# A change to a kernel

A Trainium2 kernel in raw Bass. Each change is traced through the code before it is run; then its result is given, and at the end why.

## The inputs

From the reference program:

~~~python
kernel_name = 'mk_flamingo_gated_d1_seqx_r4_92af99'
~~~

The reference program's inputs, by name, type and shape:

~~~text
x: float32 [4, 512, 512]
ctx_2048: float32 [4, 512, 512]
g_xattn: float32 [1]
g_ffn: float32 [1]
L0_xattn_Wq: float32 [512, 512]
L0_xattn_bq: float32 [512]
L0_xattn_Wk: float32 [512, 512]
L0_xattn_bk: float32 [512]
L0_xattn_Wv: float32 [512, 512]
L0_xattn_bv: float32 [512]
L0_xattn_Wo: float32 [512, 512]
L0_xattn_bo: float32 [512]
L0_ffn_weight: float32 [512, 512]
L0_ffn_scale_weight: float32 [512]
L0_ffn_bias: float32 [512]
~~~

## The kernel

This version passes the check below. Parts that the changes do not touch are left out, as marked.

~~~python
from contextlib import ExitStack
import concourse.bass as bass
from concourse import mybir
F32 = mybir.dt.float32
F32R = mybir.dt.float32r
ALU = mybir.AluOpType
ACT = mybir.ActivationFunctionType
AXIS_X = mybir.AxisListType.X
P = 128
B, S, D = 4, 512, 512
H, HD = 16, 32
KC = D // P
QH = P // HD
TILES = 2
TOK = TILES * P
CHUNKS = B * S // TOK
PER_B = S // TOK
OCT = 8
OCTS = P // OCT
PAIRS = OCT // 2
HT = H * TILES
BANK = 512
GROUPS = QH
GT = TOK // GROUPS
ROUNDS_A_BANK = BANK // (2 * GROUPS * H)
POOL_OCTS = 6
LAST_POOL_OCTS = 8
EPS = 1e-5
HI, LO = 0, 1
DMA = 16
MOVES = GROUPS * QH
WARM = (12, 6, 0, 2, 4, 3)
def reached(engine, semaphore, value):
    if not (isinstance(value, int) and value <= 0):
        engine.wait_ge(semaphore, value)
def gated_attention_kernel(nc, x, ctx_t, g_attn, g_ffn, wq_t, bq, wk_t, bk, wv_t, bv, wo_t, bo,
                           wf_t, scale, bf, v_scratch, out):
    stack = ExitStack()
    with stack:
        def sb(name, shape, dt=F32):
            return stack.enter_context(nc.sbuf_tensor(name, shape, dt))
        def psum(name, banks=1):
            return stack.enter_context(nc.psum_tensor(name, [P, banks * BANK], F32))
        def sem(name):
            return stack.enter_context(nc.semaphore(name))
        weights = {n: sb(f"{n}_parts", [P, 2, KC, D], F32R) for n in ("wv", "wq", "wk", "wo", "wf")}
        ident = sb("ident", [P, P])
        same_token = sb("same_token", [P, OCT])
        bq_col, bk_col = sb("bq_col", [P, KC]), sb("bk_col", [P, KC])
# ... lines 50 to 54 left out
        x_norm = sb("x_norm", [P, TILES, D])
# ... lines 56 to 59 left out
        rstd = [sb(f"rstd{i}", [P, TILES]) for i in (1, 2)]
        ctx_raw = sb("ctx_raw", [P, KC, TOK])
        ctx_parts = sb("ctx_parts", [P, 2, KC, TOK], F32R)
        xa_parts = sb("xa_parts", [P, 2, KC, TOK], F32R)
        x2_parts = sb("x2_parts", [P, 2, KC, TOK], F32R)
        q_t, k_t = sb("q_t", [P, GROUPS, KC, GT]), sb("k_t", [P, GROUPS, KC, GT])
        v_or_norm = sb("v_or_norm", [P, TILES, D])
        v_rows = x2_norm = v_or_norm
        q_pad = sb("q_pad", [P, GROUPS, QH, KC, GT])
# ... lines 69 to 79 left out
        attn_t = late[:, 0].rearrange("p (k n) -> p k n", k=KC)
# ... lines 81 to 89 left out
        biases_in, bv_in, consts_in = sem("biases_in"), sem("bv_in"), sem("consts_in")
        x_in, res_in, ctx_in = sem("x_in"), sem("res_in"), sem("ctx_in")
        q_moved, k_moved, k_laid = sem("q_moved"), sem("k_moved"), sem("k_laid")
        q_saved = sem("q_saved")
        k_saved = sem("k_saved")
        v_saved, v_in = sem("v_saved"), sem("v_in")
        y_saved = [sem(f"y_saved{t}") for t in range(TILES)]
        sp_passed, dve_passed = sem("sp_passed"), sem("dve_passed")
        zeroed, consts_made, gates_done, rows_scaled = (
            sem("zeroed"), sem("consts_made"), sem("gates_done"), sem("rows_scaled"))
        ctx0_lo = sem("ctx0_lo")
        w_scaled, w_hi, w_lo = sem("w_scaled"), sem("w_hi"), sem("w_lo")
        v_mm, q_mm, k_mm, o_mm, f_mm = (sem(n) for n in ("v_mm", "q_mm", "k_mm", "o_mm", "f_mm"))
        score_mm, attn_mm, x1_turned, x2_turned = (
            sem(n) for n in ("score_mm", "attn_mm", "x1_turned", "x2_turned"))
        v_out, q_out, k_out, o_out, f_out, a_out = (
            sem(n) for n in ("v_out", "q_out", "k_out", "o_out", "f_out", "a_out"))
        x1_hi, x1_lo, x2_hi, x2_lo, ctx_hi, ctx_lo, at_hi, at_lo = (
            sem(n) for n in ("x1_hi", "x1_lo", "x2_hi", "x2_lo", "ctx_hi", "ctx_lo", "at_hi", "at_lo"))
# ... lines 109 to 117 left out
        q_scratch = nc.dram_tensor("q_scratch", (P, KC * TOK), F32, kind="Internal").ap()
        k_scratch = nc.dram_tensor("k_scratch", (P, KC * TOK), F32, kind="Internal").ap()
        x_rows = x.rearrange("b s d -> (b s) d")
        out_rows = out.rearrange("b s d -> (b s) d")
        def tiles_of(rows, c):
            return rows[bass.ds(c * TOK, TOK), :].rearrange("(t p) n -> p t n", p=P)
        def by_rows(w):
            return w.rearrange("(k p) n -> p k n", p=P)
        W_ORDER = [("wk", wk_t, 0, (0, P, D // 2)), ("wq", wq_t, 1, (0, D // 2)), ("wv", wv_t, 2, (0, D // 2)),
                   ("wo", wo_t, 0, (0, D // 2)), ("wf", wf_t, 2, (0, D // 2))]
        WK, WQ, WV, WO, WF = range(len(W_ORDER))
        def piece(w, n, j):
            starts = (*W_ORDER[n][3], D)
            return w[:, :, starts[j]:starts[j + 1]]
        def pieces_to(n, j):
            return sum(len(W_ORDER[m][3]) for m in range(n)) + j + 1
# ... lines 134 to 142 left out
        def exists(c):
            return not isinstance(c, int) or 0 <= c < CHUNKS
        def first(c):
            return isinstance(c, int) and c == 0
        def final(c):
            return isinstance(c, int) and c == CHUNKS - 1
        def pool_octs(c):
            return LAST_POOL_OCTS if final(c) else POOL_OCTS
        def late_f(c):
            return isinstance(c, int) and c == CHUNKS - 3
        @block.sync
        def _(sp):
            def load_x(c):
                reached(sp, x1_turned, TILES * c)
                sp.sem_inc(sp_passed, 1)
                sp.dma_start(x_norm[:], tiles_of(x_rows, c)).then_inc(x_in, DMA)
# ... lines 159 to 161 left out
                sp.dma_start(x_res[:], tiles_of(x_rows, c)).then_inc(res_in, DMA)
            def load_ctx(c):
                reached(sp, ctx_lo, c)
                if isinstance(c, int) and c == 1:
                    sp.wait_ge(ctx0_lo, 1)
                sp.sem_inc(sp_passed, 1)
                sp.dma_start(ctx_raw[:], ctx_t[:, bass.ds(c * TOK, TOK)].rearrange(
                    "(k p) n -> p k n", p=P)).then_inc(ctx_in, DMA)
            def save_q(c):
                sp.wait_ge(q_out, KC * (c + 1))
                reached(sp, q_moved, DMA * GROUPS * c)
                sp.sem_inc(sp_passed, 1)
                sp.dma_start(q_scratch[:], q_t[:].rearrange("p t m n -> p (t m n)")).then_inc(q_saved, DMA)
            def load_q(c):
                sp.wait_ge(q_saved, DMA * (c + 1))
                sp.sem_inc(sp_passed, 1)
                reached(sp, score_mm, 2 * c)
                for t in range(GROUPS):
                    sp.dma_start(q_pad[HD * t:HD * (t + 1), t].rearrange("p q m n -> p q (m n)"),
                                 q_scratch[:].rearrange("(q d) (t x) -> t d q x", q=QH, t=GROUPS)[t]
                                 ).then_inc(q_moved, DMA)
            def save_k(c):
                sp.wait_ge(k_out, KC * (c + 1))
                reached(sp, k_moved, DMA * GROUPS * c)
                sp.sem_inc(sp_passed, 1)
                sp.dma_start(k_scratch[:], k_t[:].rearrange("p t m n -> p (t m n)")).then_inc(k_saved, DMA)
            def load_k(c):
                sp.wait_ge(k_saved, DMA * (c + 1))
                sp.sem_inc(sp_passed, 1)
                reached(sp, k_laid, c)
                for t in range(GROUPS):
                    sp.dma_start(k_rows[HD * t:HD * (t + 1)].rearrange("p q m n -> p q (m n)"),
                                 k_scratch[:].rearrange("(q d) (t x) -> t d q x", q=QH, t=GROUPS)[t]
                                 ).then_inc(k_moved, DMA)
            def save_v(c):
                sp.wait_ge(v_out, TILES * (c + 1))
                sp.sem_inc(sp_passed, 1)
                sp.dma_start(tiles_of(v_scratch, c), v_rows[:]).then_inc(v_saved, DMA)
            def load_v(c):
                sp.wait_ge(v_saved, DMA * (c + 1))
                reached(sp, attn_mm, 2 * c)
                sp.sem_inc(sp_passed, 1)
                sp.dma_start(v_keys[:], v_scratch[bass.ds(c * TOK, TOK), :].rearrange(
                    "(o t) (g d) -> (t g) o d", t=OCT, d=HD)).then_inc(v_in, DMA)
# ... lines 206 to 213 left out
            def load_w(n, j):
                _, w, slot, _ = W_ORDER[n]
                for m in range(n):
                    if W_ORDER[m][2] == slot:
                        sp.wait_ge(w_lo, pieces_to(m, len(W_ORDER[m][3]) - 1))
                sp.dma_start(piece(w_raw[slot], n, j), piece(by_rows(w), n, j)).then_inc(w_in[n, j], DMA)
            load_ctx(0)
            load_w(WK, 0)
            load_w(WK, 1)
            load_x(0)
            load_w(WK, 2)
            for col, dram in ((bk_col, bk), (bq_col, bq)):
                sp.dma_start(col[:], dram).then_inc(biases_in, DMA)
            for n in (WQ, WV):
                for j in range(2):
                    load_w(n, j)
            sp.dma_start(bv_row[:], bv.partition_broadcast(P)).then_inc(bv_in, DMA)
            load_x(1)
            load_ctx(1)
            load_w(WO, 0)
            load_w(WO, 1)
            save_k(0)
            load_k(0)
            save_q(0)
            sp.wait_ge(zeroed, 1)
            load_q(0)
            save_v(0)
            load_w(WF, 0)
            load_w(WF, 1)
            sp.dma_start(scale_row[:], scale.partition_broadcast(P)).then_inc(consts_in, DMA)
            for n_gate, dram in enumerate((g_attn, g_ffn)):
                sp.dma_start(gates[:, n_gate:n_gate + 1], dram.partition_broadcast(P)).then_inc(consts_in, DMA)
            for row, dram in ((bo_row, bo), (bf_row, bf)):
                sp.dma_start(row[:], dram.partition_broadcast(P)).then_inc(consts_in, DMA)
            load_v(0)
            load_x(2)
            def sync_step(i):
                if late_f(i - 2):
# ... lines 252 to 254 left out
                if exists(i + 2):
                    load_ctx(i + 2)
                if exists(i + 1):
                    save_k(i + 1)
                    load_k(i + 1)
                    save_q(i + 1)
                    load_q(i + 1)
                if exists(i + 1):
# ... lines 263 to 274 left out
        def _(pe):
            def bank_free(user, c, b):
                if user in ("v", "o", "f"):
                    pe.wait_ge({"v": v_out, "o": o_out, "f": f_out}[user], TILES * c + b + 1)
                elif user:
                    pe.wait_ge({"q": q_out, "k": k_out}[user], KC * c + 2 * (b + 1))
            def product(dst, left, right, low_ready=None):
                terms = [(k, a, b) for a, b in ((HI, HI), (HI, LO), (LO, HI)) for k in range(KC)]
                for n, (k, a, b) in enumerate(terms):
                    if low_ready and (k, a) == (0, LO):
                        low_ready()
                    last = pe.matmul(dst, left(a, k), right(b, k), start=(n == 0), stop=(n == len(terms) - 1))
                return last
            def rows_layer(parts, w, done, high_ready, low_ready=None, halves=False):
                for t in range(TILES):
                    high_ready(t)
                    for n, (bank, cols) in enumerate(
                            last_tile if halves and t == TILES - 1 else ((acc[t], slice(0, D)),)):
                        product(bank[:, cols], lambda a, k: parts[:, a, k, P * t:P * (t + 1)],
                                lambda b, k: weights[w][:, b, k, cols],
                                (lambda: low_ready(t)) if low_ready and n == 0 else None).then_inc(done, 1)
            def cols_layer(w, parts, done, prev, prev_c, w_new=None, between=None):
                for b in range(2):
                    bank_free(prev, prev_c, b)
                    for m in (2 * b, 2 * b + 1):
                        if between and m == 2:
                            between()
                        if w_new is not None and P * m in W_ORDER[w_new][3]:
                            pe.wait_ge(w_lo, pieces_to(w_new, W_ORDER[w_new][3].index(P * m)))
                        last = product(acc[b][:, TOK * (m % 2):TOK * (m % 2 + 1)],
                                       lambda a, k: weights[w][:, a, k, P * m:P * (m + 1)],
                                       lambda c, k: parts[:, c, k, :])
                    last.then_inc(done, 1)
            def turn(src, done, t):
                for k in range(KC):
                    last = pe.transpose(turn_ps[t][:, P * k:P * (k + 1)], src[:, t, P * k:P * (k + 1)], ident[:])
                last.then_inc(done, 1)
            def turn_x1(c, prev):
                for t in range(TILES):
                    pe.wait_ge(n_done[0], TILES * c + t + 1)
                    prev(t)
                    turn(x_norm, x1_turned, t)
            def turn_x2(c, prev, tiles=range(TILES)):
                for t in tiles:
                    pe.wait_ge(n_done[1], TILES * c + t + 1)
                    prev(t)
                    turn(x2_norm, x2_turned, t)
            def x1_read(c):
                return lambda t: pe.wait_ge(x1_lo, TILES * c + t + 1)
            def x2_read(c):
                return lambda t: pe.wait_ge(x2_lo, TILES * c + t + 1)
            def v_layer(c):
                rows_layer(ctx_parts, "wv", v_mm, lambda t: bank_free("q", c, t))
            def q_layer(c, w_new=None):
                pe.wait_ge(x1_lo, TILES * (c + 1))
                cols_layer("wq", xa_parts, q_mm, "k", c, w_new)
            def k_layer(c, prev, prev_c, w_new=None, between=None):
                pe.wait_ge(ctx_lo, c + 1)
                cols_layer("wk", ctx_parts, k_mm, prev, prev_c, w_new, between)
            def o_layer(c, prev, prev_c):
                def high_ready(t):
                    pe.wait_ge(at_hi, TILES * c + t + 1)
                    bank_free(prev, prev_c, t)
                rows_layer(xa_parts, "wo", o_mm, high_ready, lambda t: pe.wait_ge(at_lo, TILES * c + t + 1))
            def f_layer(c, prev, prev_c, in_tile_0=None):
                def high_ready(t):
                    pe.wait_ge(x2_hi, TILES * c + t + 1)
                    bank_free(prev, prev_c, t)
                def low_ready(t):
                    if in_tile_0 and t == 0:
                        in_tile_0()
                    pe.wait_ge(x2_lo, TILES * c + t + 1)
                rows_layer(x2_parts, "wf", f_mm, high_ready, low_ready, halves=final(c))
# ... lines 348 to 375 left out
            def keep_clock(count):
                for _ in range(count):
                    pe.matmul(score_ps[0][:, :P], ident[:], ident[:], start=True, stop=True)
            pe.wait_ge(consts_made, 1)
            keep_clock(WARM[0])
            pe.wait_ge(ctx0_lo, 1)
            k_layer(0, None, 0, w_new=WK, between=lambda: turn_x1(0, lambda t: None))
            q_layer(0, w_new=WQ)
            pe.wait_ge(w_lo, pieces_to(WV, 1))
            v_layer(0)
            turn_x1(1, x1_read(0))
            keep_clock(WARM[1])
            def tensor_step(i):
                if exists(i):
                    score(i)
                if late_f(i - 2):
                    f_layer(i - 2, "v", i)
                if exists(i - 1):
                    if not exists(i - 2):
                        pe.wait_ge(w_lo, pieces_to(WO, 1))
                    o_layer(i - 1, *(("f", i - 2) if exists(i - 2) else ("v", i)))
                if exists(i + 1):
                    k_layer(i + 1, *(("o", i - 1) if exists(i - 1) else ("v", i)))
                    q_layer(i + 1)
                if exists(i):
                    attend(i)
                if exists(i + 1):
                    if exists(i - 1):
                        turn_x2(i - 1, x1_read(i + 1))
                    v_layer(i + 1)
                    if exists(i - 1) and not late_f(i - 1):
                        if not exists(i - 2):
                            pe.wait_ge(w_lo, pieces_to(WF, 1))
                        f_layer(i - 1, "v", i + 1)
                else:
                    keep_clock(WARM[2 * (i - CHUNKS) + 4])
                    turn_x2(i - 1, x2_read(i - 2), (0,))
                    keep_clock(WARM[2 * (i - CHUNKS) + 5])
                    f_layer(i - 1, "o", i - 1, lambda: turn_x2(i - 1, x2_read(i - 2), (1,)))
                if exists(i + 2):
                    turn_x1(i + 2, x2_read(i - 1) if exists(i - 1) else x1_read(i + 1))
            steps(pe, tensor_step)
        @block.scalar
        def _(act):
            def high(dst, src):
                return nc.scalar.activation(dst, src, ACT.Identity)
            def turned_hi(parts, ready, done, c, free):
                for t in range(TILES):
                    act.wait_ge(ready, TILES * c + t + 1)
                    free()
                    high(parts[:, HI, :, P * t:P * (t + 1)],
                         turn_ps[t][:].rearrange("p (k n) -> p k n", k=KC)).then_inc(done, 1)
            def x1_high(c):
                def free():
                    if exists(c - 2):
                        act.wait_ge(o_mm, TILES * (c - 1))
                    else:
                        reached(act, q_mm, 2 * c)
                turned_hi(xa_parts, x1_turned, x1_hi, c, free)
            def x2_high(c):
                turned_hi(x2_parts, x2_turned, x2_hi, c, lambda: reached(act, f_mm, TILES * c))
            def ctx_high(c):
                act.wait_ge(ctx_in, DMA * (c + 1))
                reached(act, v_mm, 2 * c)
                high(ctx_parts[:, HI], ctx_raw[:]).then_inc(ctx_hi, 1)
            def exp(c):
                act.wait_ge(s_sub, c + 1)
                nc.scalar.activation(probs[:], probs[:], ACT.Exp).then_inc(s_exp, 1)
            def cols_bias(c, dst, bias, ready, taken, each, done):
                reached(act, taken, each * c)
                for m in range(KC):
                    if m % 2 == 0:
                        act.wait_ge(ready, 2 * c + m // 2 + 1)
                    nc.scalar.activation(
                        dst[:, :, m, :],
                        acc[m // 2][:, TOK * (m % 2):TOK * (m % 2 + 1)].rearrange("p (t n) -> p t n", t=GROUPS),
                        ACT.Identity, bias=bias[:, m:m + 1]).then_inc(done, 1)
            def q_bias(c):
                cols_bias(c, q_t, bq_col, q_mm, q_saved, DMA, q_out)
            def k_bias(c):
                cols_bias(c, k_t, bk_col, k_mm, k_saved, DMA, k_out)
            def lay_keys(c):
                act.wait_ge(k_moved, DMA * GROUPS * (c + 1))
                reached(act, score_mm, 2 * c)
                nc.scalar.activation(k_keys[:].rearrange("p n (m q) -> p n m q", q=QH),
                                     k_rows[:].rearrange("p q m n -> p n m q"), ACT.Identity).then_inc(k_laid, 1)
            def attn_copy(c, tile):
                if tile == 0:
                    act.wait_ge(attn_mm, 2 * (c + 1))
                    reached(act, at_lo, TILES * c)
                    if first(c):
                        act.wait_ge(w_lo, pieces_to(WF, 1))
                for t in range(tile * GROUPS // TILES, (tile + 1) * GROUPS // TILES):
                    for q in range(QH):
                        nc.scalar.activation(
                            attn_t[HD * q:HD * (q + 1), :, GT * t:GT * (t + 1)]
                            .rearrange("p m (o e) -> p m o e", e=OCT),
                            attn_ps[HD * t:HD * (t + 1), :].rearrange(
                                "p (o q m e) -> p q m o e", q=QH, m=KC, e=OCT)[:, q], ACT.Identity).then_inc(a_out, 1)
            def attn_high(c, tile):
                if tile == 0:
                    act.wait_ge(q_mm, 2 * (c + 2) if exists(c + 1) else 2 * CHUNKS)
                act.wait_ge(a_out, MOVES * c + MOVES // TILES * (tile + 1))
                high(xa_parts[:, HI, :, P * tile:P * (tile + 1)],
                     attn_t[:, :, P * tile:P * (tile + 1)]).then_inc(at_hi, 1)
            def w_high(n, j):
                name, _, slot, _ = W_ORDER[n]
                if n == WF:
                    act.wait_ge(w_scaled, j + 1)
                else:
                    act.wait_ge(w_in[n, j], DMA)
                high(piece(weights[name][:, HI], n, j), piece(w_raw[slot], n, j)).then_inc(w_hi, 1)
            ctx_high(0)
            for n, j in ((WK, 0), (WK, 1), (WK, 2), (WQ, 0), (WQ, 1)):
                w_high(n, j)
            x1_high(0)
            act.wait_ge(biases_in, 2 * DMA)
            k_bias(0)
            w_high(WV, 0)
            w_high(WV, 1)
            q_bias(0)
            w_high(WO, 0)
            w_high(WO, 1)
            ctx_high(1)
            x1_high(1)
            lay_keys(0)
            def scalar_step(i):
                if exists(i):
                    exp(i)
                if exists(i + 1):
                    if not first(i):
                        x1_high(i + 1)
                    k_bias(i + 1)
                if first(i):
                    act.wait_ge(consts_in, 5 * DMA)
                    nc.scalar.activation(tanh_g[:], gates[:], ACT.Tanh).then_inc(gates_done, 1)
                if exists(i + 1):
                    q_bias(i + 1)
                if first(i):
                    w_high(WF, 0)
                    w_high(WF, 1)
                if exists(i):
                    attn_copy(i, 0)
                if exists(i - 1):
                    x2_high(i - 1)
                if exists(i):
                    attn_copy(i, 1)
                if exists(i + 1):
                    lay_keys(i + 1)
                if exists(i):
                    attn_high(i, 0)
                    attn_high(i, 1)
                if exists(i + 2):
                    ctx_high(i + 2)
            steps(act, scalar_step)
        @block.vector
        def _(dve):
            def low(dst, src, hi):
                return nc.vector.tensor_tensor(dst, src, hi.bitcast(F32), ALU.subtract)
            def turned_lo(parts, hi_done, done, c, tiles=range(TILES)):
                for t in tiles:
                    dve.wait_ge(hi_done, TILES * c + t + 1)
                    n = slice(P * t, P * (t + 1))
                    low(parts[:, LO, :, n], turn_ps[t][:].rearrange("p (k n) -> p k n", k=KC),
                        parts[:, HI, :, n]).then_inc(done, 1)
# ... lines 541 to 556 left out
            def norm_stats(which, src, c, tiles=(0, 1)):
                for t in tiles:
                    row_stats(which, src, c, t)
                variance(which, c, tiles)
            def norm_apply(which, src, dst, c, tiles=(0, 1)):
                dve.wait_ge(n_rstd[which], TILES * c + tiles[-1] + 1)
                for t in tiles:
                    nc.vector.tensor_scalar(dst[:, t, :], src[:, t, :], moments[which][:, t, 0:1],
                                            rstd[which][:, t:t + 1], ALU.subtract, ALU.mult
                                            ).then_inc(n_done[which], 1)
            def second_stats(c, t):
                norm_stats(1, x2, c, (t,))
# ... lines 569 to 577 left out
            def w_low(n, j):
                name, _, slot, _ = W_ORDER[n]
                dve.wait_ge(w_hi, pieces_to(n, j))
                low(piece(weights[name][:, LO], n, j), piece(w_raw[slot], n, j),
                    piece(weights[name][:, HI], n, j)).then_inc(w_lo, 1)
            def v_bias(c, t):
                dve.wait_ge(v_mm, TILES * c + t + 1)
                if exists(c - 2):
                    dve.wait_ge(x2_turned, TILES * (c - 1))
                else:
                    reached(dve, v_saved, DMA * c)
                nc.vector.tensor_tensor(v_rows[:, t, :], acc[t][:], bv_row[:], ALU.add).then_inc(v_out, 1)
# ... lines 590 to 596 left out
            def own(token):
                return turned[:, :, token, token, :]
# ... lines 599 to 619 left out
            def spread_first(c):
                dve.wait_ge(s_back, c + 1)
                reached(dve, attn_mm, 2 * c)
                n = OCTS - pool_octs(c)
                nc.vector.tensor_tensor(
                    spread[:, :n].rearrange("p o h t -> p (o h) t"),
                    probs_t[:, :n].rearrange("p o h -> p (o h)").unsqueeze(2).broadcast_to([P, n * HT, OCT]),
                    same_token[:].unsqueeze(1).broadcast_to([P, n * HT, OCT]), ALU.mult).then_inc(spread_dve, 1)
            def attn_low(c, t):
                dve.wait_ge(at_hi, TILES * c + t + 1)
                n = slice(P * t, P * (t + 1))
                low(xa_parts[:, LO, :, n], attn_t[:, :, n], xa_parts[:, HI, :, n]).then_inc(at_lo, 1)
            def f_residual(c, t):
                dve.wait_ge(x2_biased, TILES * c + t + 1)
                for n, (bank, cols) in enumerate(
                        last_tile if final(c) and t == TILES - 1 else ((acc[t], slice(0, D)),)):
                    dve.wait_ge(f_mm, TILES * c + t + n + 1)
                    nc.vector.scalar_tensor_tensor(x2[:, t, cols], bank[:, cols], tanh_g[:, 1:2], x2[:, t, cols],
                                                   ALU.mult, ALU.add).then_inc(f_out, 1)
            def o_residual(c, t):
                reached(dve, y_saved[t], DMA * c)
                dve.wait_ge(o_mm, TILES * c + t + 1)
                dve.wait_ge(res_biased, TILES * c + t + 1)
                nc.vector.scalar_tensor_tensor(x2[:, t, :], acc[t][:], tanh_g[:, 0:1], x_res[:, t, :],
                                               ALU.mult, ALU.add).then_inc(o_out, 1)
            dve.wait_ge(ctx_hi, 1)
            low(ctx_parts[:, LO, :KC // 2], ctx_raw[:, :KC // 2], ctx_parts[:, HI, :KC // 2]).then_inc(ctx0_lo, 1)
            w_low(WK, 0)
            w_low(WK, 1)
            norm_stats(0, x_norm, 0)
            norm_apply(0, x_norm, x_norm, 0)
            w_low(WK, 2)
            w_low(WQ, 0)
            turned_lo(xa_parts, x1_hi, x1_lo, 0)
            w_low(WQ, 1)
            w_low(WV, 0)
            w_low(WV, 1)
            norm_stats(0, x_norm, 1)
            norm_apply(0, x_norm, x_norm, 1)
            dve.wait_ge(bv_in, DMA)
            v_bias(0, 0)
            w_low(WO, 0)
            w_low(WO, 1)
            v_bias(0, 1)
            turned_lo(xa_parts, x1_hi, x1_lo, 1)
            def vector_step(i):
                if final(i - 1):
                    return last_step(i)
                scores_turn(i)
                if first(i - 1):
                    o_residual(i - 1, 0)
                softmax_a(i)
                if final(i):
                    return last_softmax_step(i)
                if first(i - 1):
                    o_residual(i - 1, 1)
                elif exists(i - 1):
                    o_residual(i - 1, 0)
                softmax_b(i)
                if exists(i - 1) and not first(i - 1):
                    o_residual(i - 1, 1)
                if exists(i + 1) and not first(i):
                    turned_lo(xa_parts, x1_hi, x1_lo, i + 1)
                spread_first(i)
                if first(i):
                    dve.wait_ge(consts_in, 5 * DMA)
                    scale_w(0)
                    scale_w(1)
# ... lines 688 to 742 left out
        def _(pool):
            def root(which, c, first=0, count=TILES):
                t = slice(first, first + count)
                pool.wait_ge(n_eps[which], TILES * c + first + count)
                nc.gpsimd.tensor_tensor(rstd[which][:, t], var_eps[which][:, t], minus_half[:, t],
                                        ALU.pow).then_inc(n_rstd[which], count)
            def ctx_low(c, first_k=0):
                pool.wait_ge(ctx_hi, c + 1)
                k = slice(first_k, KC)
                nc.gpsimd.tensor_tensor(ctx_parts[:, LO, k], ctx_raw[:, k], ctx_parts[:, HI, k].bitcast(F32),
                                        ALU.subtract).then_inc(ctx_lo, 1)
            def res_bias(c):
                pool.wait_ge(res_in, DMA * (c + 1))
                for t in range(TILES):
                    nc.gpsimd.tensor_tensor(x_res[:, t, :], x_res[:, t, :], bo_row[:], ALU.add
                                            ).then_inc(res_biased, 1)
# ... lines 759 to 782 left out
            pool.wait_ge(made, 4)
            nc.gpsimd.affine_select(out=same_token[:], in_=same_token[:], compare_op=ALU.is_ge, fill=0.0,
                                    base=H - 1, pattern=[[H, OCT]], channel_multiplier=-1).then_inc(consts_made, 1)
            ctx_low(0, KC // 2)
            root(0, 0)
            nc.gpsimd.memset(q_pad[:], 0.0).then_inc(zeroed, 1)
            root(0, 1)
            ctx_low(1)
            pool.wait_ge(w_lo, pieces_to(WO, 1))
# ... lines 792 to 809 left out
def kernel(**inputs):
# ... lines 811 to 815 left out
    def cols(v):
        return v.reshape(KC, P).T
# ... lines 818 to 830 left out
    args = [nc.dram_tensor(k, v.shape, _mybir.dt.from_np(v.dtype), kind="ExternalInput").ap()
            for k, v in arrays.items()]
    args.append(nc.dram_tensor("v_scratch", (B * S, D), _mybir.dt.float32, kind="Internal").ap())
    args.append(nc.dram_tensor("out", (B, S, D), _mybir.dt.float32, kind="ExternalOutput").ap())
# ... lines 835 to 838 left out
~~~

## The check

Each version is built for the chip and then run in the instruction-level simulator with its race detector on. The run must end, and the outputs must be finite and agree with the reference within bounds. A version can fail by a data race, a semaphore race, a deadlock, NaN or inf, wrong values, a read of memory that it has not written, or a refusal by the build. The simulator fills memory that was never written with NaN and refuses most reads of bytes that still belong to an earlier tile.

## Change 1, to the kernel above

~~~diff
--- before.py
+++ after.py
@@ -29,7 +29,7 @@
 HI, LO = 0, 1
 DMA = 16
 MOVES = GROUPS * QH
-WARM = (12, 6, 0, 2, 4, 3)
+WARM = (12, 0, 2, 4, 3)
 def reached(engine, semaphore, value):
     if not (isinstance(value, int) and value <= 0):
         engine.wait_ge(semaphore, value)
@@ -60,7 +60,8 @@
         rstd = [sb(f"rstd{i}", [P, TILES]) for i in (1, 2)]
         ctx_raw = sb("ctx_raw", [P, KC, TOK])
         ctx_parts = sb("ctx_parts", [P, 2, KC, TOK], F32R)
-        xa_parts = sb("xa_parts", [P, 2, KC, TOK], F32R)
+        x1_parts = sb("x1_parts", [P, 2, KC, TOK], F32R)
+        at_parts = sb("at_parts", [P, 2, KC, TOK], F32R)
         x2_parts = sb("x2_parts", [P, 2, KC, TOK], F32R)
         q_t, k_t = sb("q_t", [P, GROUPS, KC, GT]), sb("k_t", [P, GROUPS, KC, GT])
         v_or_norm = sb("v_or_norm", [P, TILES, D])
@@ -97,7 +98,6 @@
         sp_passed, dve_passed = sem("sp_passed"), sem("dve_passed")
         zeroed, consts_made, gates_done, rows_scaled = (
             sem("zeroed"), sem("consts_made"), sem("gates_done"), sem("rows_scaled"))
-        ctx0_lo = sem("ctx0_lo")
         w_scaled, w_hi, w_lo = sem("w_scaled"), sem("w_hi"), sem("w_lo")
         v_mm, q_mm, k_mm, o_mm, f_mm = (sem(n) for n in ("v_mm", "q_mm", "k_mm", "o_mm", "f_mm"))
         score_mm, attn_mm, x1_turned, x2_turned = (
@@ -123,9 +123,9 @@
             return rows[bass.ds(c * TOK, TOK), :].rearrange("(t p) n -> p t n", p=P)
         def by_rows(w):
             return w.rearrange("(k p) n -> p k n", p=P)
-        W_ORDER = [("wk", wk_t, 0, (0, P, D // 2)), ("wq", wq_t, 1, (0, D // 2)), ("wv", wv_t, 2, (0, D // 2)),
+        W_ORDER = [("wk", wk_t, 0, (0, P, D // 2)), ("wv", wv_t, 2, (0, D // 2)), ("wq", wq_t, 1, (0, D // 2)),
                    ("wo", wo_t, 0, (0, D // 2)), ("wf", wf_t, 2, (0, D // 2))]
-        WK, WQ, WV, WO, WF = range(len(W_ORDER))
+        WK, WV, WQ, WO, WF = range(len(W_ORDER))
         def piece(w, n, j):
             starts = (*W_ORDER[n][3], D)
             return w[:, :, starts[j]:starts[j + 1]]
@@ -162,8 +162,6 @@
                 sp.dma_start(x_res[:], tiles_of(x_rows, c)).then_inc(res_in, DMA)
             def load_ctx(c):
                 reached(sp, ctx_lo, c)
-                if isinstance(c, int) and c == 1:
-                    sp.wait_ge(ctx0_lo, 1)
                 sp.sem_inc(sp_passed, 1)
                 sp.dma_start(ctx_raw[:], ctx_t[:, bass.ds(c * TOK, TOK)].rearrange(
                     "(k p) n -> p k n", p=P)).then_inc(ctx_in, DMA)
@@ -218,34 +216,36 @@
                         sp.wait_ge(w_lo, pieces_to(m, len(W_ORDER[m][3]) - 1))
                 sp.dma_start(piece(w_raw[slot], n, j), piece(by_rows(w), n, j)).then_inc(w_in[n, j], DMA)
             load_ctx(0)
-            load_w(WK, 0)
-            load_w(WK, 1)
+            for j in range(3):
+                load_w(WK, j)
             load_x(0)
-            load_w(WK, 2)
+            for j in range(2):
+                load_w(WV, j)
             for col, dram in ((bk_col, bk), (bq_col, bq)):
                 sp.dma_start(col[:], dram).then_inc(biases_in, DMA)
-            for n in (WQ, WV):
-                for j in range(2):
-                    load_w(n, j)
             sp.dma_start(bv_row[:], bv.partition_broadcast(P)).then_inc(bv_in, DMA)
+            for j in range(2):
+                load_w(WQ, j)
+            load_ctx(1)
+            save_k(0)
             load_x(1)
-            load_ctx(1)
+            load_k(0)
             load_w(WO, 0)
+            save_v(0)
             load_w(WO, 1)
-            save_k(0)
-            load_k(0)
             save_q(0)
             sp.wait_ge(zeroed, 1)
             load_q(0)
-            save_v(0)
+            save_k(1)
+            load_v(0)
             load_w(WF, 0)
             load_w(WF, 1)
             sp.dma_start(scale_row[:], scale.partition_broadcast(P)).then_inc(consts_in, DMA)
             for n_gate, dram in enumerate((g_attn, g_ffn)):
                 sp.dma_start(gates[:, n_gate:n_gate + 1], dram.partition_broadcast(P)).then_inc(consts_in, DMA)
+            load_k(1)
             for row, dram in ((bo_row, bo), (bf_row, bf)):
                 sp.dma_start(row[:], dram.partition_broadcast(P)).then_inc(consts_in, DMA)
-            load_v(0)
             load_x(2)
             def sync_step(i):
                 if late_f(i - 2):
@@ -255,8 +255,9 @@
                 if exists(i + 2):
                     load_ctx(i + 2)
                 if exists(i + 1):
-                    save_k(i + 1)
-                    load_k(i + 1)
+                    if not first(i):
+                        save_k(i + 1)
+                        load_k(i + 1)
                     save_q(i + 1)
                     load_q(i + 1)
                 if exists(i + 1):
@@ -278,32 +279,39 @@
                     pe.wait_ge({"v": v_out, "o": o_out, "f": f_out}[user], TILES * c + b + 1)
                 elif user:
                     pe.wait_ge({"q": q_out, "k": k_out}[user], KC * c + 2 * (b + 1))
-            def product(dst, left, right, low_ready=None):
-                terms = [(k, a, b) for a, b in ((HI, HI), (HI, LO), (LO, HI)) for k in range(KC)]
+            def product(dst, left, right, low_ready=None, right_low_ready=None, right_low_last=False):
+                mixed = ((LO, HI), (HI, LO)) if right_low_last else ((HI, LO), (LO, HI))
+                terms = [(k, a, b) for a, b in ((HI, HI), *mixed) for k in range(KC)]
                 for n, (k, a, b) in enumerate(terms):
                     if low_ready and (k, a) == (0, LO):
                         low_ready()
+                    if right_low_ready and (k, b) == (0, LO):
+                        right_low_ready()
                     last = pe.matmul(dst, left(a, k), right(b, k), start=(n == 0), stop=(n == len(terms) - 1))
                 return last
-            def rows_layer(parts, w, done, high_ready, low_ready=None, halves=False):
+            def rows_layer(parts, w, done, high_ready, low_ready=None, halves=False, w_low_ready=None):
                 for t in range(TILES):
                     high_ready(t)
                     for n, (bank, cols) in enumerate(
                             last_tile if halves and t == TILES - 1 else ((acc[t], slice(0, D)),)):
                         product(bank[:, cols], lambda a, k: parts[:, a, k, P * t:P * (t + 1)],
                                 lambda b, k: weights[w][:, b, k, cols],
-                                (lambda: low_ready(t)) if low_ready and n == 0 else None).then_inc(done, 1)
-            def cols_layer(w, parts, done, prev, prev_c, w_new=None, between=None):
-                for b in range(2):
+                                (lambda: low_ready(t)) if low_ready and n == 0 else None,
+                                w_low_ready if t == 0 else None, bool(w_low_ready)).then_inc(done, 1)
+            def cols_layer(w, parts, done, prev, prev_c, w_new=None, low_ready=None, blocks=range(2)):
+                for b in blocks:
                     bank_free(prev, prev_c, b)
                     for m in (2 * b, 2 * b + 1):
-                        if between and m == 2:
-                            between()
+                        w_low_ready = None
                         if w_new is not None and P * m in W_ORDER[w_new][3]:
-                            pe.wait_ge(w_lo, pieces_to(w_new, W_ORDER[w_new][3].index(P * m)))
+                            ready = pieces_to(w_new, W_ORDER[w_new][3].index(P * m))
+                            pe.wait_ge(w_hi, ready)
+                            def w_low_ready(ready=ready):
+                                pe.wait_ge(w_lo, ready)
                         last = product(acc[b][:, TOK * (m % 2):TOK * (m % 2 + 1)],
                                        lambda a, k: weights[w][:, a, k, P * m:P * (m + 1)],
-                                       lambda c, k: parts[:, c, k, :])
+                                       lambda c, k: parts[:, c, k, :],
+                                       w_low_ready, low_ready if m == 0 else None)
                     last.then_inc(done, 1)
             def turn(src, done, t):
                 for k in range(KC):
@@ -323,19 +331,31 @@
                 return lambda t: pe.wait_ge(x1_lo, TILES * c + t + 1)
             def x2_read(c):
                 return lambda t: pe.wait_ge(x2_lo, TILES * c + t + 1)
-            def v_layer(c):
-                rows_layer(ctx_parts, "wv", v_mm, lambda t: bank_free("q", c, t))
-            def q_layer(c, w_new=None):
-                pe.wait_ge(x1_lo, TILES * (c + 1))
-                cols_layer("wq", xa_parts, q_mm, "k", c, w_new)
-            def k_layer(c, prev, prev_c, w_new=None, between=None):
-                pe.wait_ge(ctx_lo, c + 1)
-                cols_layer("wk", ctx_parts, k_mm, prev, prev_c, w_new, between)
+            def v_layer(c, prev="q", t_done=None):
+                def high_ready(t):
+                    if t_done and t == 1:
+                        t_done()
+                    bank_free(prev, c, t)
+                    if first(c) and t == 0:
+                        pe.wait_ge(w_hi, pieces_to(WV, 1))
+                rows_layer(ctx_parts, "wv", v_mm, high_ready,
+                           w_low_ready=(lambda: pe.wait_ge(w_lo, pieces_to(WV, 1))) if first(c) else None)
+            def q_layer(c, prev="k", prev_c=None, w_new=None, blocks=range(2)):
+                if 0 in blocks:
+                    pe.wait_ge(x1_lo, TILES * (c + 1))
+                cols_layer("wq", x1_parts, q_mm, prev, c if prev_c is None else prev_c, w_new, blocks=blocks)
+            def k_layer(c, prev, prev_c):
+                if first(c):
+                    pe.wait_ge(ctx_hi, c + 1)
+                    cols_layer("wk", ctx_parts, k_mm, prev, prev_c, WK, lambda: pe.wait_ge(ctx_lo, c + 1))
+                else:
+                    pe.wait_ge(ctx_lo, c + 1)
+                    cols_layer("wk", ctx_parts, k_mm, prev, prev_c)
             def o_layer(c, prev, prev_c):
                 def high_ready(t):
                     pe.wait_ge(at_hi, TILES * c + t + 1)
                     bank_free(prev, prev_c, t)
-                rows_layer(xa_parts, "wo", o_mm, high_ready, lambda t: pe.wait_ge(at_lo, TILES * c + t + 1))
+                rows_layer(at_parts, "wo", o_mm, high_ready, lambda t: pe.wait_ge(at_lo, TILES * c + t + 1))
             def f_layer(c, prev, prev_c, in_tile_0=None):
                 def high_ready(t):
                     pe.wait_ge(x2_hi, TILES * c + t + 1)
@@ -378,39 +398,45 @@
                     pe.matmul(score_ps[0][:, :P], ident[:], ident[:], start=True, stop=True)
             pe.wait_ge(consts_made, 1)
             keep_clock(WARM[0])
-            pe.wait_ge(ctx0_lo, 1)
-            k_layer(0, None, 0, w_new=WK, between=lambda: turn_x1(0, lambda t: None))
-            q_layer(0, w_new=WQ)
-            pe.wait_ge(w_lo, pieces_to(WV, 1))
-            v_layer(0)
+            k_layer(0, None, 0)
+            v_layer(0, "k", lambda: turn_x1(0, lambda t: None))
+            q_layer(0, "v", 0, WQ)
+            k_layer(1, "q", 0)
             turn_x1(1, x1_read(0))
-            keep_clock(WARM[1])
+            q_layer(1, blocks=(0,))
             def tensor_step(i):
                 if exists(i):
                     score(i)
                 if late_f(i - 2):
                     f_layer(i - 2, "v", i)
-                if exists(i - 1):
-                    if not exists(i - 2):
-                        pe.wait_ge(w_lo, pieces_to(WO, 1))
-                    o_layer(i - 1, *(("f", i - 2) if exists(i - 2) else ("v", i)))
-                if exists(i + 1):
-                    k_layer(i + 1, *(("o", i - 1) if exists(i - 1) else ("v", i)))
-                    q_layer(i + 1)
+                if first(i):
+                    q_layer(1, blocks=(1,))
+                    v_layer(1)
+                elif first(i - 1):
+                    k_layer(2, "v", 1)
+                    pe.wait_ge(w_lo, pieces_to(WO, 1))
+                    o_layer(0, "k", 2)
+                    q_layer(2, "o", 0)
+                else:
+                    if exists(i - 1):
+                        o_layer(i - 1, "f", i - 2)
+                    if exists(i + 1):
+                        k_layer(i + 1, "o", i - 1)
+                        q_layer(i + 1)
                 if exists(i):
                     attend(i)
                 if exists(i + 1):
                     if exists(i - 1):
                         turn_x2(i - 1, x1_read(i + 1))
-                    v_layer(i + 1)
+                        v_layer(i + 1)
                     if exists(i - 1) and not late_f(i - 1):
                         if not exists(i - 2):
                             pe.wait_ge(w_lo, pieces_to(WF, 1))
                         f_layer(i - 1, "v", i + 1)
                 else:
+                    keep_clock(WARM[2 * (i - CHUNKS) + 3])
+                    turn_x2(i - 1, x2_read(i - 2), (0,))
                     keep_clock(WARM[2 * (i - CHUNKS) + 4])
-                    turn_x2(i - 1, x2_read(i - 2), (0,))
-                    keep_clock(WARM[2 * (i - CHUNKS) + 5])
                     f_layer(i - 1, "o", i - 1, lambda: turn_x2(i - 1, x2_read(i - 2), (1,)))
                 if exists(i + 2):
                     turn_x1(i + 2, x2_read(i - 1) if exists(i - 1) else x1_read(i + 1))
@@ -427,11 +453,8 @@
                          turn_ps[t][:].rearrange("p (k n) -> p k n", k=KC)).then_inc(done, 1)
             def x1_high(c):
                 def free():
-                    if exists(c - 2):
-                        act.wait_ge(o_mm, TILES * (c - 1))
-                    else:
-                        reached(act, q_mm, 2 * c)
-                turned_hi(xa_parts, x1_turned, x1_hi, c, free)
+                    reached(act, q_mm, 2 * c)
+                turned_hi(x1_parts, x1_turned, x1_hi, c, free)
             def x2_high(c):
                 turned_hi(x2_parts, x2_turned, x2_hi, c, lambda: reached(act, f_mm, TILES * c))
             def ctx_high(c):
@@ -441,19 +464,20 @@
             def exp(c):
                 act.wait_ge(s_sub, c + 1)
                 nc.scalar.activation(probs[:], probs[:], ACT.Exp).then_inc(s_exp, 1)
-            def cols_bias(c, dst, bias, ready, taken, each, done):
-                reached(act, taken, each * c)
-                for m in range(KC):
+            def cols_bias(c, dst, bias, ready, taken, each, done, blocks):
+                if 0 in blocks:
+                    reached(act, taken, each * c)
+                for m in [m for b in blocks for m in (2 * b, 2 * b + 1)]:
                     if m % 2 == 0:
                         act.wait_ge(ready, 2 * c + m // 2 + 1)
                     nc.scalar.activation(
                         dst[:, :, m, :],
                         acc[m // 2][:, TOK * (m % 2):TOK * (m % 2 + 1)].rearrange("p (t n) -> p t n", t=GROUPS),
                         ACT.Identity, bias=bias[:, m:m + 1]).then_inc(done, 1)
-            def q_bias(c):
-                cols_bias(c, q_t, bq_col, q_mm, q_saved, DMA, q_out)
-            def k_bias(c):
-                cols_bias(c, k_t, bk_col, k_mm, k_saved, DMA, k_out)
+            def q_bias(c, blocks=range(2)):
+                cols_bias(c, q_t, bq_col, q_mm, q_saved, DMA, q_out, blocks)
+            def k_bias(c, blocks=range(2)):
+                cols_bias(c, k_t, bk_col, k_mm, k_saved, DMA, k_out, blocks)
             def lay_keys(c):
                 act.wait_ge(k_moved, DMA * GROUPS * (c + 1))
                 reached(act, score_mm, 2 * c)
@@ -474,9 +498,9 @@
                                 "p (o q m e) -> p q m o e", q=QH, m=KC, e=OCT)[:, q], ACT.Identity).then_inc(a_out, 1)
             def attn_high(c, tile):
                 if tile == 0:
-                    act.wait_ge(q_mm, 2 * (c + 2) if exists(c + 1) else 2 * CHUNKS)
+                    reached(act, o_mm, TILES * c)
                 act.wait_ge(a_out, MOVES * c + MOVES // TILES * (tile + 1))
-                high(xa_parts[:, HI, :, P * tile:P * (tile + 1)],
+                high(at_parts[:, HI, :, P * tile:P * (tile + 1)],
                      attn_t[:, :, P * tile:P * (tile + 1)]).then_inc(at_hi, 1)
             def w_high(n, j):
                 name, _, slot, _ = W_ORDER[n]
@@ -486,44 +510,52 @@
                     act.wait_ge(w_in[n, j], DMA)
                 high(piece(weights[name][:, HI], n, j), piece(w_raw[slot], n, j)).then_inc(w_hi, 1)
             ctx_high(0)
-            for n, j in ((WK, 0), (WK, 1), (WK, 2), (WQ, 0), (WQ, 1)):
+            for n, j in ((WK, 0), (WK, 1), (WK, 2), (WV, 0), (WV, 1)):
                 w_high(n, j)
+            act.wait_ge(biases_in, 2 * DMA)
+            k_bias(0, (0,))
+            w_high(WQ, 0)
+            k_bias(0, (1,))
+            w_high(WQ, 1)
             x1_high(0)
-            act.wait_ge(biases_in, 2 * DMA)
-            k_bias(0)
-            w_high(WV, 0)
-            w_high(WV, 1)
-            q_bias(0)
+            ctx_high(1)
+            q_bias(0, (0,))
             w_high(WO, 0)
+            q_bias(0, (1,))
             w_high(WO, 1)
-            ctx_high(1)
+            lay_keys(0)
+            k_bias(1)
             x1_high(1)
-            lay_keys(0)
+            q_bias(1, (0,))
             def scalar_step(i):
                 if exists(i):
                     exp(i)
-                if exists(i + 1):
-                    if not first(i):
-                        x1_high(i + 1)
+                if exists(i + 1) and not first(i):
+                    x1_high(i + 1)
                     k_bias(i + 1)
                 if first(i):
                     act.wait_ge(consts_in, 5 * DMA)
                     nc.scalar.activation(tanh_g[:], gates[:], ACT.Tanh).then_inc(gates_done, 1)
-                if exists(i + 1):
-                    q_bias(i + 1)
                 if first(i):
+                    q_bias(1, (1,))
+                    lay_keys(1)
                     w_high(WF, 0)
                     w_high(WF, 1)
+                elif exists(i + 1):
+                    q_bias(i + 1)
                 if exists(i):
                     attn_copy(i, 0)
                 if exists(i - 1):
                     x2_high(i - 1)
+                if first(i):
+                    attn_high(i, 0)
                 if exists(i):
                     attn_copy(i, 1)
-                if exists(i + 1):
+                if exists(i + 1) and not first(i):
                     lay_keys(i + 1)
                 if exists(i):
-                    attn_high(i, 0)
+                    if not first(i):
+                        attn_high(i, 0)
                     attn_high(i, 1)
                 if exists(i + 2):
                     ctx_high(i + 2)
@@ -628,7 +660,7 @@
             def attn_low(c, t):
                 dve.wait_ge(at_hi, TILES * c + t + 1)
                 n = slice(P * t, P * (t + 1))
-                low(xa_parts[:, LO, :, n], attn_t[:, :, n], xa_parts[:, HI, :, n]).then_inc(at_lo, 1)
+                low(at_parts[:, LO, :, n], attn_t[:, :, n], at_parts[:, HI, :, n]).then_inc(at_lo, 1)
             def f_residual(c, t):
                 dve.wait_ge(x2_biased, TILES * c + t + 1)
                 for n, (bank, cols) in enumerate(
@@ -643,44 +675,42 @@
                 nc.vector.scalar_tensor_tensor(x2[:, t, :], acc[t][:], tanh_g[:, 0:1], x_res[:, t, :],
                                                ALU.mult, ALU.add).then_inc(o_out, 1)
             dve.wait_ge(ctx_hi, 1)
-            low(ctx_parts[:, LO, :KC // 2], ctx_raw[:, :KC // 2], ctx_parts[:, HI, :KC // 2]).then_inc(ctx0_lo, 1)
-            w_low(WK, 0)
-            w_low(WK, 1)
+            low(ctx_parts[:, LO], ctx_raw[:], ctx_parts[:, HI]).then_inc(ctx_lo, 1)
+            for j in range(3):
+                w_low(WK, j)
             norm_stats(0, x_norm, 0)
-            norm_apply(0, x_norm, x_norm, 0)
-            w_low(WK, 2)
-            w_low(WQ, 0)
-            turned_lo(xa_parts, x1_hi, x1_lo, 0)
-            w_low(WQ, 1)
             w_low(WV, 0)
             w_low(WV, 1)
+            norm_apply(0, x_norm, x_norm, 0)
+            w_low(WQ, 0)
+            dve.wait_ge(bv_in, DMA)
+            v_bias(0, 0)
+            w_low(WQ, 1)
+            turned_lo(x1_parts, x1_hi, x1_lo, 0)
+            v_bias(0, 1)
+            w_low(WO, 0)
             norm_stats(0, x_norm, 1)
             norm_apply(0, x_norm, x_norm, 1)
-            dve.wait_ge(bv_in, DMA)
-            v_bias(0, 0)
-            w_low(WO, 0)
             w_low(WO, 1)
-            v_bias(0, 1)
-            turned_lo(xa_parts, x1_hi, x1_lo, 1)
+            turned_lo(x1_parts, x1_hi, x1_lo, 1)
             def vector_step(i):
                 if final(i - 1):
                     return last_step(i)
                 scores_turn(i)
-                if first(i - 1):
-                    o_residual(i - 1, 0)
                 softmax_a(i)
                 if final(i):
                     return last_softmax_step(i)
-                if first(i - 1):
-                    o_residual(i - 1, 1)
-                elif exists(i - 1):
+                if exists(i - 1) and not first(i - 1):
                     o_residual(i - 1, 0)
                 softmax_b(i)
                 if exists(i - 1) and not first(i - 1):
                     o_residual(i - 1, 1)
                 if exists(i + 1) and not first(i):
-                    turned_lo(xa_parts, x1_hi, x1_lo, i + 1)
+                    turned_lo(x1_parts, x1_hi, x1_lo, i + 1)
                 spread_first(i)
+                if first(i - 1):
+                    o_residual(i - 1, 0)
+                    o_residual(i - 1, 1)
                 if first(i):
                     dve.wait_ge(consts_in, 5 * DMA)
                     scale_w(0)
@@ -746,10 +776,9 @@
                 pool.wait_ge(n_eps[which], TILES * c + first + count)
                 nc.gpsimd.tensor_tensor(rstd[which][:, t], var_eps[which][:, t], minus_half[:, t],
                                         ALU.pow).then_inc(n_rstd[which], count)
-            def ctx_low(c, first_k=0):
+            def ctx_low(c):
                 pool.wait_ge(ctx_hi, c + 1)
-                k = slice(first_k, KC)
-                nc.gpsimd.tensor_tensor(ctx_parts[:, LO, k], ctx_raw[:, k], ctx_parts[:, HI, k].bitcast(F32),
+                nc.gpsimd.tensor_tensor(ctx_parts[:, LO], ctx_raw[:], ctx_parts[:, HI].bitcast(F32),
                                         ALU.subtract).then_inc(ctx_lo, 1)
             def res_bias(c):
                 pool.wait_ge(res_in, DMA * (c + 1))
@@ -783,9 +812,8 @@
             pool.wait_ge(made, 4)
             nc.gpsimd.affine_select(out=same_token[:], in_=same_token[:], compare_op=ALU.is_ge, fill=0.0,
                                     base=H - 1, pattern=[[H, OCT]], channel_multiplier=-1).then_inc(consts_made, 1)
-            ctx_low(0, KC // 2)
+            nc.gpsimd.memset(q_pad[:], 0.0).then_inc(zeroed, 1)
             root(0, 0)
-            nc.gpsimd.memset(q_pad[:], 0.0).then_inc(zeroed, 1)
             root(0, 1)
             ctx_low(1)
             pool.wait_ge(w_lo, pieces_to(WO, 1))
~~~

### Trace

1. The diff in order.
 - WARM loses one entry.
 - `xa_parts` splits into `x1_parts` and `at_parts` (SBUF, 2*4*256*4 = 8 KiB more per partition).
 - `ctx0_lo` goes. W_ORDER becomes WK, WV, WQ, WO, WF.
 - `load_ctx` loses a wait. The SP prologue is reordered, with `save_k(1)`/`load_k(1)` pulled out of step 0.
 - PE: `product`, `rows_layer` and `cols_layer` get finer w_hi/w_lo/ctx waits. `q_layer` can run by blocks. New order in the prologue and steps 0 and 1. WARM indices move.
 - ACT: x1_high and attn_high wait on q_mm and o_mm; bias blocks; new prologue and step 0.
 - DVE: ctx 0's low half becomes one op on ctx_lo; new prologue; `o_residual(0, *)` comes later.
 - Pool: `ctx_low(0)` goes and the q_pad memset comes earlier.

2. WARM. Old indices at i=7 were 2 and 3 (0, 2), at i=8 were 4 and 5 (4, 3). New `2 * (i - CHUNKS) + 3` gives 1 and 2 (0, 2), then 3 and 4 (4, 3). Same counts and in range.

3. Space. Lines 50 to 89 are partly left out, with overlays such as `late`, so the total cannot be formed. The growth is 8 KiB; nothing printed shows an overflow.

4. Weight counts. Pieces are WK 1-3, WV 4-5, WQ 6-7, WO 8-9, WF 10-11. ACT issues WK0-2, WV0-1, WQ0, WQ1, WO0, WO1, WF; DVE's w_low follows the same order. WO waits for w_lo 3 (slot 0) and WF for w_lo 5 (slot 2). Each raw slot is reused only after its low half was taken.

5. Does PE read a weight half too early? In k_layer(0), m=0,1,2 wait for w_hi 1,2,3 before the HI*HI terms; m=3 lies in piece 2. `(k, a) == (0, LO)` fires once, before the first low weight, and waits w_lo. The right operand's low half waits `ctx_lo >= 1` at m=0. In v_layer(0) the weight is on the right: w_hi 5 is waited first, then order (LO,HI),(HI,LO), with w_lo 5 at the first b=LO in tile 0. ctx LO was already waited for. In q_layer(0), m=0 waits w_hi 6 and m=2 waits 7, with matching w_lo. All read halves are covered.

6. ctx_lo now has two incrementers. DVE gives 1. Pool's `ctx_low(1)` waits `ctx_hi >= 2`, which ACT gives after `ctx_in >= 32`, from a DMA that SP issues after `ctx_lo >= 1`. So Pool's increment cannot meet a wait meant for DVE's, and ctx_raw is not overwritten under DVE's read. ctx_high(1) also waits v_mm 2, after PE's k_layer(0) and v_layer(0).

7. Prologue banks. v_layer(0) on acc[0] waits k_out 2, on acc[1] k_out 4; q_layer(0) waits v_out 1, 2; k_layer(1) waits q_out 2, 4; q_layer(1) block 0 waits k_out 6. Step 0's block 1 waits k_out 8, and v_layer(1) waits q_out 6, 8. Each reader of each bank is finished before PE writes. The two column groups of one bank run one after the other on PE, and the reader starts after the second.

8. Can the prologue hang? PE's tile 1 of v_layer(0) needs turn_x1(0), so n_done 2: DVE has norm_apply(0) after w_low(WV,1), which needs w_hi 5 from ACT before any k_bias. ACT then does k_bias(0) and x1_high(0), needing k_mm and x1_turned. DVE's v_bias(0,0) needs v_mm 1, which PE reaches before turning. turned_lo(0) needs x1_hi, then v_bias(0,1) needs v_mm 2. q_layer(0) needs x1_lo 2, v_out 1 and 2; nothing points back.

9. k_layer(1) needs ctx_lo 2. Pool has root(0,1) in front, so DVE's norm_stats(1), so w_low(WO,0), so w_high(WO,0) after q_bias(0,(0,)), which needs q_mm 1. q_layer(0) is earlier on PE than k_layer(1). SP reaches load_w(WO,0) after save_k(0), load_x(1) (x1_turned 2) and load_k(0). load_w(WO,1) follows save_v(0), needing v_out 2, given before. ACT's lay_keys(0) needs k_moved 64, already issued. k_bias(1) then gives k_out 8 for save_k(1). No cycle.

10. SP later: load_k(1) waits k_saved 32 and k_laid 1. ACT's tanh needs consts_in 80, with two row loads behind load_k(1); k_laid 1 comes from the ACT prologue, so it opens. ACT's q_bias(1,(1,)) needs q_mm 4 from PE step 0 after score(0), and lay_keys(1) needs k_moved 128 and score_mm 2. Both precede any PE wait on them. save_k(1) overwrites k_scratch after k_moved 64. Step 0 skips the chunk 1 pair, so each is issued once, and sp_passed totals agree after step 0.

11. Moved loads and overlays: load_v(0) now precedes the WF load. It follows save_q(0), whose q_out 4 implies PE passed w_lo 7, stronger than the slot wait it skipped. load_k(0) follows k_out 4, implying w_lo 3. No raw WK can be lost through a hidden alias at either load, and no raw WQ at load_v(0).

12. x1_parts: x1_high(c) waits `q_mm >= 2c`; for c=2 that is 4, both blocks of q_layer(1). That PE work waited x1_lo, so DVE's reads ended. at_parts: attn_high(c,0) waits `o_mm >= 2c`, 0 at c=0, 2 at c=1, 14 at c=7; o_layer(c-1) comes earlier in PE's step c, so it opens. Step 0's early attn_high(0,0) waits a_out 8, exactly tile 0's moves. Every printed user is renamed.

13. PE step 1: k_layer(2,"v",1) waits v_out 3, 4 and ctx_lo 3; o_layer(0,"k",2) waits k_out 10, 12; q_layer(2,"o",0) waits o_out 1, 2; v_layer(2) waits q_out 10, 12; f_layer(0) waits v_out 5, 6. ACT gives k_bias(2) after exp(1) and x1_high(2), whose x1_turned 6 comes in PE step 0. DVE's o_residual(0) now follows turned_lo(2) and spread_first(1), needing s_back 2 and attn_mm 2, neither needing o_out on printed lines.

14. Question: o_mm 1 now depends on Pool's ctx_low(2). If Pool placed it behind an op waiting for o_out of chunk 0, a ring would form. pool_step is left out. ACT issues ctx_high(2) at the end of step 0, which allows Pool to do it in step 0, but the printed text does not settle this.

15. turn_ps: turn_x1(1) waits x1_lo 1, 2; turn_x1(2) x1_lo 3, 4; turn_x2(0) x1_lo 5, 6, given before o_residual(0). v_layer inside `if exists(i - 1)` skips only i=0, already done. The q_pad memset still posts zeroed, which SP waits on.

16. Weighing. No fault follows from the printed lines. The riskiest new access is PE reading weight halves on w_hi alone, closed by `pe.wait_ge(w_lo, ready)` before the first low term. Left over are the unseen Pool order for ctx_low(2) and the SBUF total. The forecast is a pass.

Verdict before the run: it passes the check (chance of passing: 80 in 100).

### Result

The version passed the check. It also gave the right result on a Trainium2 chip.

## Why change 1 passed

A near version deadlocked:

~~~text
DeadlockException: Deadlock detected!
simulate(): machine quiescent with 30 timeline(s) still parked — deadlock:
  core 0 I-151: parked on SemWait { wait: SyncWait { sync_type: semaphore, id: 136, ant_name: Some("o_out"), wait_mode: sem_ge_imm, wait_value: Some(2), wait_reg: None }, receive_overhead_ns: 0 }
  core 0 I-2027: parked on SemWait { wait: SyncWait { sync_type: semaphore, id: 149, ant_name: Some("s_sub"), wait_mode: sem_ge_imm, wait_value: Some(2), wait_reg: None }, receive_overhead_ns: 8 }
[cut]
~~~

From that version to this one:

~~~diff
--- before.py
+++ after.py
@@ -531,8 +531,5 @@
                 if exists(i):
                     exp(i)
-                if first(i - 1):
-                    k_bias(2)
-                    x1_high(2)
-                elif exists(i + 1) and not first(i):
+                if exists(i + 1) and not first(i):
                     x1_high(i + 1)
                     k_bias(i + 1)
@@ -701,12 +698,8 @@
                     return last_step(i)
                 scores_turn(i)
-                if first(i - 1):
-                    o_residual(i - 1, 0)
                 softmax_a(i)
                 if final(i):
                     return last_softmax_step(i)
-                if first(i - 1):
-                    o_residual(i - 1, 1)
-                elif exists(i - 1):
+                if exists(i - 1) and not first(i - 1):
                     o_residual(i - 1, 0)
                 softmax_b(i)
@@ -716,4 +709,7 @@
                     turned_lo(x1_parts, x1_hi, x1_lo, i + 1)
                 spread_first(i)
+                if first(i - 1):
+                    o_residual(i - 1, 0)
+                    o_residual(i - 1, 1)
                 if first(i):
                     dve.wait_ge(consts_in, 5 * DMA)
~~~

The riskiest place is step 1, where the change moves `o_layer(0, "k", 2)` behind `k_layer(2, "v", 1)`. Tile 0 of that layer now waits `k_out >= 10`. On ACT, `k_bias(2)` gives it, but only after `exp(1)`, which waits `s_sub >= 2`.

The near version kept `o_residual(i - 1, 0)` on DVE before `softmax_a(i)`. That call waits `o_mm >= 1`, which needs `o_layer(0)`. The ring is `o_mm` 1, `k_out` 10, `s_sub` 2 and back to DVE. The message shows I-2027 parked on `s_sub` 2, which fits `exp(1)`. I-151 on `o_out` 2 is likely a waiter downstream of the same stall; the printed part names no engine. That the increment of `s_sub` stands in `softmax_a` is likely too, since its body is left out.

The passing version calls both `o_residual` parts for `first(i - 1)` after `spread_first(i)`, so DVE can do the softmax first. `spread_first(1)` waits `s_back >= 2` and `attn_mm >= 2`, the latter from `attend(0)`, so the printed waits do not need `o_mm`.

In the kernel before the change, `o_residual` stood in the early place safely, because PE ran `o_layer(0, "v", 1)` before `k_layer(2, ...)`. The rule comes from the code: each engine's stream stops at its unmet wait. The swap of `k_bias(2)` and `x1_high(2)` leaves both behind `exp(1)`.

The trace in hindsight. The forecast was right. Step 13 decided it: it recounted `k_out` 10, 12, put `k_bias(2)` after `exp(1)`, and put `o_residual(0)` after `spread_first(1)`. It did not name `s_sub` 2 or the ring that the old place of `o_residual` would have closed, so the real risk is only partly covered. Step 14 rested on the left-out `pool_step`; the pass settles that its order of `ctx_low(2)` closes no ring in this version. Step 3 left the SBUF total open; the build shows that the extra 8 KiB fits. Steps 10 and 13 also lean on left-out bodies such as `score`, `attend` and `softmax_a`.

To carry over. When a matmul layer is moved behind another on PE and so waits for a new bank reader, follow that reader's engine back to its own earlier waits, and check that the engine feeding those is not parked first on the moved layer's result.
